# A change to a kernel

A Trainium2 kernel in Tile for eight cores. Each change is traced through the code before it is run; then its result is given, and at the end why.

## The inputs

From the reference program:

~~~python
kernel_name = 'mk_seq_postln_d1_jaxref_r4_318cc2'
_drawn_inputs = setup_float32
def setup_float32(seed: int=0):
    np.random.seed(seed)
    _w = jnp.asarray
    def _L0_attn_setup():
        import jax, jax.numpy as jnp
        import numpy as np
        key = jax.random.key(0)
        ks = jax.random.split(key, 5)
        B, S, D = (1, 1024, 512)
        H, Dh = (16, 128)
        scale = 1.0 / np.sqrt(D).astype(np.float32)
        return {'x': jax.random.normal(ks[0], (B, S, D), dtype=jnp.float32), 'W_K': jax.random.normal(ks[1], (H, Dh, D), dtype=jnp.float32) * scale, 'W_Q': jax.random.normal(ks[2], (H, Dh, D), dtype=jnp.float32) * scale, 'W_V': jax.random.normal(ks[3], (H, Dh, D), dtype=jnp.float32) * scale, 'W_O': jax.random.normal(ks[4], (D, H * Dh), dtype=jnp.float32) * scale}
    _L0_attn_in = _L0_attn_setup()
    def _L0_ffn_setup():
        import jax, jax.numpy as jnp
        import numpy as np
        B, T = (1, 128)
        DIM = 512
        MOE_INTER = 352
        N_EXPERTS = 64
        TOPK = 6
        N_SHARED = 2
        SHARED_INTER = N_SHARED * MOE_INTER
        CAPACITY = 128
        ROUTE_SCALE = 1.0
        key = jax.random.key(0)
        ks = jax.random.split(key, 8)
        def w(k, shape, fan_in):
            return jax.random.normal(k, shape, jnp.float32) * fan_in ** (-0.5)
        return {'x': jax.random.normal(ks[0], (B, T, DIM), jnp.float32), 'gate_w': w(ks[1], (N_EXPERTS, DIM), DIM), 'w1': w(ks[2], (N_EXPERTS, MOE_INTER, DIM), DIM), 'w2': w(ks[3], (N_EXPERTS, DIM, MOE_INTER), MOE_INTER), 'w3': w(ks[4], (N_EXPERTS, MOE_INTER, DIM), DIM), 'sw1': w(ks[5], (SHARED_INTER, DIM), DIM), 'sw2': w(ks[6], (DIM, SHARED_INTER), SHARED_INTER), 'sw3': w(ks[7], (SHARED_INTER, DIM), DIM)}
    _L0_ffn_in = _L0_ffn_setup()
    _d = {'L0_attn_x': _L0_attn_in['x'], 'L0_attn_W_K': _L0_attn_in['W_K'], 'L0_attn_W_Q': _L0_attn_in['W_Q'], 'L0_attn_W_V': _L0_attn_in['W_V'], 'L0_attn_W_O': _L0_attn_in['W_O'], 'L0_ffn_gate_w': _L0_ffn_in['gate_w'], 'L0_ffn_w1': _L0_ffn_in['w1'], 'L0_ffn_w2': _L0_ffn_in['w2'], 'L0_ffn_w3': _L0_ffn_in['w3'], 'L0_ffn_sw1': _L0_ffn_in['sw1'], 'L0_ffn_sw2': _L0_ffn_in['sw2'], 'L0_ffn_sw3': _L0_ffn_in['sw3']}
    _x0 = _d['L0_attn_x']
    _d['L0_attn_x'] = jax.random.normal(jax.random.fold_in(jax.random.key(0), 1), (1, 2048, 512), dtype=_x0.dtype)
    del _x0
    return _d
def setup_float32(seed=0):
    import zlib
    import numpy as np
    out = dict(_drawn_inputs(seed))
    spreads = {}
    factors = {}
    for name, (base, spread) in spreads.items():
        noise = np.random.default_rng([zlib.crc32(name.encode()), seed]).standard_normal(out[name].shape)
        drawn = base * np.exp(spread * noise) if base else spread * noise
        out[name] = jnp.asarray(drawn.astype(out[name].dtype))
    for name, factor in factors.items():
        out[name] = (out[name] * factor).astype(out[name].dtype)
    return out
def setup_inputs():
    return {k: jnp.asarray(v).astype(jnp.bfloat16) for k, v in setup_float32(0).items()}
~~~

## The kernel

This version passes the check below.

~~~python
import concourse.bass as bass
import concourse.tile as tile
from concourse import mybir
AX = ("core_a", "core_b", "hbm")
BF = mybir.dt.bfloat16
F32 = mybir.dt.float32
I32 = mybir.dt.int32
U32 = mybir.dt.uint32
ACT = mybir.ActivationFunctionType
OP = mybir.AluOpType
AXX = mybir.AxisListType.X
ET = mybir.EngineType
SAFE_LO, SAFE_HI = 1e-20, 1e30
RG = [list(range(8))]
def input_shard_spec():
    return {
        "L0_attn_W_K": (AX, None, None),
        "L0_attn_W_Q": (AX, None, None),
        "L0_attn_W_V": (AX, None, None),
        "L0_attn_W_O": (None, AX),
        "L0_ffn_w1": (AX, None, None),
        "L0_ffn_w2": (AX, None, None),
        "L0_ffn_w3": (AX, None, None),
        "L0_ffn_sw1": (AX, None),
        "L0_ffn_sw3": (AX, None),
        "L0_ffn_sw2": (None, AX),
    }
def kernel(tc, ins, outs):
    nc = tc.nc
    x = ins["L0_attn_x"]
    x = x[0, :, :]
    out = outs[0][0, :, :]
    WK, WQ, WV, WO = (ins["L0_attn_W_" + s] for s in "KQVO")
    GW, W1, W2, W3, SW1, SW2, SW3 = (
        ins["L0_ffn_" + s] for s in ("gate_w", "w1", "w2", "w3", "sw1", "sw2", "sw3")
    )
    pid = nc.partition_id()
    from contextlib import ExitStack
    with ExitStack() as st:
        cst = st.enter_context(tc.tile_pool(name="cst", bufs=1))
        ps_b = st.enter_context(tc.tile_pool(name="ps_b", bufs=4, space=bass.MemoryType.PSUM))
        ps_z = st.enter_context(tc.tile_pool(name="ps_z", bufs=4, space=bass.MemoryType.PSUM))
        dr = st.enter_context(tc.tile_pool(name="dr", bufs=1, space=bass.MemoryType.DRAM))
        wk = st.enter_context(tc.tile_pool(name="wk", bufs=1))
        wn = st.enter_context(tc.tile_pool(name="wn", bufs=3))
        pp = st.enter_context(tc.tile_pool(name="pp", bufs=4))
        ident = cst.tile([128, 128], BF, name="ident")
        nc.gpsimd.memset(ident[:], 1.0)
        nc.gpsimd.affine_select(out=ident[:], in_=ident[:], compare_op=OP.is_equal, fill=0.0, base=0,
                                pattern=[[-1, 128]], channel_multiplier=1)
        evac_n = [0]
        def evac(o, i):
            evac_n[0] += 1
            if evac_n[0] % 2:
                nc.vector.tensor_copy(o, i)
            else:
                nc.scalar.copy(o, i)
        wq_ns = []
        for j, W in enumerate((WQ, WK, WV)):
            wq_ns.append(wn.tile([128, 2, 512], BF, name="wq_n%d" % j, tag="a1"))
            (nc.scalar if j % 2 == 0 else nc.sync).dma_start(out=wq_ns[j][:], in_=W.rearrange("h p d -> p h d"))
        x_sbs = [cst.tile([128, 8, 512], BF, name="x_sb%d" % i, tag="big%d" % i) for i in range(2)]
        for j in range(8):
            (nc.scalar if j % 2 else nc.sync).dma_start(out=x_sbs[j // 4][:, 2 * (j % 4):2 * (j % 4) + 2, :],
                              in_=x[256 * j:256 * (j + 1), :].rearrange("(t p) d -> p t d", p=128))
        wo_n = wn.tile([128, 4, 256], BF, name="wo_n", tag="a3")
        nc.scalar.dma_start(out=wo_n[:], in_=WO.rearrange("(a p) f -> p a f", p=128))
        s1_n = wn.tile([88, 2, 512], BF, name="s1_n", tag="a3")
        nc.scalar.dma_start(out=s1_n[:, 0, :], in_=SW1[:, :])
        nc.scalar.dma_start(out=s1_n[:, 1, :], in_=SW3[:, :])
        s2_n = wn.tile([128, 4, 88], BF, name="s2_n", tag="a2")
        nc.scalar.dma_start(out=s2_n[:], in_=SW2.rearrange("(a p) f -> p a f", p=128))
        gw_n = wn.tile([64, 512], BF, name="gw_n", tag="a2")
        nc.scalar.dma_start(out=gw_n[:], in_=GW[:, :])
        x_own = cst.tile([128, 2, 512], BF, name="x_own", tag="x_own")
        for c in range(2):
            nc.sync.dma_start(out=x_own[:, c, :], in_=x[bass.ds(pid * 128 + c * 1024, 128), :])
        Xd = dr.tile([2048, 512], BF, name="Xd")
        Pd = dr.tile([2176, 512], BF, name="Pd")
        triu = cst.tile([128, 128], BF, name="triu")
        nc.gpsimd.memset(triu[:], 1.0)
        nc.gpsimd.affine_select(out=triu[:], in_=triu[:], compare_op=OP.is_ge, fill=0.0, base=0,
                                pattern=[[1, 128]], channel_multiplier=-1)
        mhalf = cst.tile([128, 1], F32, name="mhalf")
        nc.gpsimd.memset(mhalf[:], -0.5)
        onef = cst.tile([128, 1], F32, name="onef")
        nc.gpsimd.memset(onef[:], 1.0)
        ones = cst.tile([128, 128], BF, name="ones")
        nc.gpsimd.memset(ones[:], 1.0)
        io16 = cst.tile([128, 16], F32, name="io16")
        nc.gpsimd.iota(io16[:], pattern=[[1, 16]], base=0, channel_multiplier=0, allow_small_or_imprecise_dtypes=True)
        tok2 = cst.tile([128, 2], F32, name="tok2")
        nc.gpsimd.iota(tok2[:], pattern=[[1, 2]], base=0, channel_multiplier=2, allow_small_or_imprecise_dtypes=True)
        qpos = cst.tile([128, 16], F32, name="qpos")
        nc.gpsimd.iota(qpos[:], pattern=[[128, 16]], base=0, channel_multiplier=1, allow_small_or_imprecise_dtypes=True)
        t256 = cst.tile([128, 8, 64], BF, name="t256")
        nc.gpsimd.iota(t256[:], pattern=[[256, 8], [0, 64]], base=0, channel_multiplier=0, allow_small_or_imprecise_dtypes=True)
        dump = cst.tile([128, 1], F32, name="dump")
        nc.gpsimd.iota(dump[:], pattern=[[0, 1]], base=2048, channel_multiplier=1, allow_small_or_imprecise_dtypes=True)
        bd = cst.tile([128, 8, 8], F32, name="bd")
        nc.gpsimd.memset(bd[:], 1.0)
        nc.gpsimd.affine_select(out=bd[:], in_=bd[:], compare_op=OP.is_ge, fill=0.0, base=0,
                                pattern=[[-16, 8], [0, 8]], channel_multiplier=1)
        nc.gpsimd.affine_select(out=bd[:], in_=bd[:], compare_op=OP.is_ge, fill=0.0, base=15,
                                pattern=[[16, 8], [0, 8]], channel_multiplier=-1)
        hm = cst.tile([128, 16], F32, name="hm")
        nc.gpsimd.memset(hm[:], 0.0)
        for e in range(8):
            nc.gpsimd.affine_select(out=hm[:], in_=hm[:], compare_op=OP.not_equal, fill=1.0, base=-16 * e,
                                    pattern=[[-1, 16]], channel_multiplier=1)
        wT = cst.tile([128, 3, 4, 256], BF, name="wT")
        for j in range(3):
            t = ps_b.tile([128, 4, 256], BF, name="tr", tag="b")
            for h in range(2):
                for dk in range(4):
                    nc.tensor.transpose(t[:, dk, h * 128:(h + 1) * 128], wq_ns[j][:, h, dk * 128:(dk + 1) * 128], ident[:])
            evac(wT[:, j, :, :], t[:])
        xTs = [cst.tile([128, 4, 1024], BF, name="xT%d" % i, tag="big%d" % (2 + i)) for i in range(2)]
        def xpose(tt):
            t = ps_b.tile([128, 4, 256], BF, name="tr", tag="b")
            for a in range(2):
                for dk in range(4):
                    nc.tensor.transpose(t[:, dk, a * 128:(a + 1) * 128], x_sbs[tt // 4][:, 2 * (tt % 4) + a, dk * 128:(dk + 1) * 128], ident[:])
            evac(xTs[tt // 4][:, :, (tt % 4) * 256:(tt % 4 + 1) * 256], t[:])
        qT = cst.tile([128, 2, 2048], BF, name="qT", tag="big5")
        kT = cst.tile([128, 2, 2048], BF, name="kT", tag="big6")
        v1 = cst.tile([128, 16, 2, 129], BF, name="v1", tag="big7")
        nc.vector.memset(v1[:, :, :, 128:129], 1.0)
        def qkv(g):
            for j, dst in ((0, qT), (1, kT)):
                for h in range(2):
                    m = ps_b.tile([128, 512], F32, name="mm", tag="b")
                    for dk in range(4):
                        nc.tensor.matmul(m[:], lhsT=wT[:, j, dk, h * 128:(h + 1) * 128],
                                         rhs=xTs[g // 2][:, dk, (g % 2) * 512:(g % 2 + 1) * 512], start=dk == 0, stop=dk == 3)
                    evac(dst[:, h, g * 512:(g + 1) * 512], m[:])
            for tp in range(2):
                m = ps_b.tile([128, 2, 256], F32, name="mm", tag="b")
                for a in range(2):
                    t = g * 4 + tp * 2 + a
                    for dk in range(4):
                        nc.tensor.matmul(m[:, a, :], lhsT=xTs[t // 8][:, dk, (t % 8) * 128:(t % 8 + 1) * 128], rhs=wT[:, 2, dk, :],
                                         start=dk == 0, stop=dk == 3)
                t0 = g * 4 + tp * 2
                evac(v1[:, t0:t0 + 2, :, 0:128], m[:].rearrange("p a (h e) -> p a h e", h=2))
        SC = 1.0 / float(128.0) ** 0.5
        zTs = [cst.tile([128, 8, 2, 128], BF, name="zT%d" % c, tag="zT%d" % c) for c in range(2)]
        rsums = [cst.tile([128, 2, 8], F32, name="rsum%d" % c) for c in range(2)]
        flags = {}
        def guard_flag(c):
            ok = wk.tile([128, 2, 16], F32, name="ok")
            okc = wk.tile([128, 1], F32, name="okc")
            rs = rsums[c][:].rearrange("p h t -> p (h t)")
            nc.vector.tensor_scalar(ok[:, 0, :], rs, SAFE_LO, None, op0=OP.is_ge)
            nc.vector.scalar_tensor_tensor(ok[:, 1, :], rs, SAFE_HI, ok[:, 0, :], op0=OP.is_le, op1=OP.mult, accum_out=okc[:])
            m = ps_b.tile([128, 512], F32, name="mm", tag="b")
            nc.tensor.matmul(m[0:1, 0:1], lhsT=okc[:], rhs=onef[:], start=True, stop=True)
            flags[c] = cst.tile([1, 1], I32, name="cnt%d" % c)
            nc.vector.tensor_copy(flags[c][:], m[0:1, 0:1])
        def guard(c):
            v = nc.values_load(flags[c][:], min_val=0, max_val=2048)
            with tc.If(v < 2048):
                for h in range(2):
                    with tc.For_i(0, 8, 1) as qt:
                        safe_attn(c, h, qt)
        def safe_attn(c, h, qt):
            nch = 2 * c + 2
            mx = wk.tile([128, 4], F32, name="mx")
            nb = wk.tile([128, 1], F32, name="nb")
            thr = wk.tile([128, 1], F32, name="thr")
            nc.vector.tensor_copy(thr[:], qpos[:, bass.ds(qt + c * 8, 1)])
            rm = wk.tile([128, 2, 512], F32, name="rm", tag="zr")
            r, mk = rm[:, 0, :], rm[:, 1, :]
            def scores(j):
                s = ps_b.tile([128, 512], F32, name="s", tag="b")
                nc.tensor.matmul(s[:], lhsT=qT[:, h, bass.ds(qt * 128 + c * 1024, 128)], rhs=kT[:, h, j * 512:(j + 1) * 512],
                                 start=True, stop=True)
                nc.gpsimd.iota(mk, pattern=[[1, 512]], base=j * 512, channel_multiplier=0, allow_small_or_imprecise_dtypes=True)
                nc.vector.tensor_scalar(mk, mk, thr[:], -3e38, op0=OP.is_gt, op1=OP.mult)
                nc.vector.tensor_tensor(r, s[:], mk, op=OP.add)
            for j in range(nch):
                scores(j)
                nc.vector.tensor_reduce(mx[:, j:j + 1], r, axis=AXX, op=OP.max)
            nc.vector.tensor_reduce(nb[:], mx[:, 0:nch], axis=AXX, op=OP.max)
            z = ps_z.tile([128, 2, 256], F32, name="z", tag="z")
            for j in range(nch):
                scores(j)
                nc.vector.tensor_scalar(r, r, nb[:], None, op0=OP.subtract)
                P = pp.tile([128, 512], BF, name="P")
                nc.scalar.activation(P[:], r, ACT.Exp, scale=SC)
                t = ps_b.tile([128, 4, 128], BF, name="tr", tag="b")
                for a in range(4):
                    nc.tensor.transpose(t[:, a, :], P[:, a * 128:(a + 1) * 128], ident[:])
                PT = pp.tile([128, 512], BF, name="P")
                nc.vector.tensor_copy(PT[:], t[:].rearrange("p a q -> p (a q)"))
                for a in range(4):
                    k = 4 * j + a
                    nc.tensor.matmul(z[:, 0, 0:129], lhsT=PT[:, a * 128:(a + 1) * 128], rhs=v1[:, k, h, :],
                                     start=k == 0, stop=k == 4 * nch - 1)
            nc.vector.reciprocal(nb[:], z[:, 0, 128:129])
            zn = pp.tile([128, 512], BF, name="P")
            nc.vector.tensor_scalar(zn[:, 0:128], z[:, 0, 0:128], nb[:], None, op0=OP.mult)
            t = ps_b.tile([128, 4, 128], BF, name="tr", tag="b")
            nc.tensor.transpose(t[:, 0, :], zn[:, 0:128], ident[:])
            nc.vector.tensor_copy(zTs[c][:, bass.ds(qt, 1), h, :], t[:, 0:1, :])
        def attn(g, h):
            c = g // 2
            zz = [ps_z.tile([128, 2, 256], F32, name="z", tag="z") for _ in range(2)]
            kts = list(range(4 * g, 4 * g + 4)) + list(range(4 * g))
            for kt in kts:
                off = max(0, kt - 4 * g) * 128
                s = ps_b.tile([128, 512], F32, name="s", tag="b")
                nc.tensor.matmul(s[:, off:512], lhsT=kT[:, h, kt * 128:(kt + 1) * 128],
                                 rhs=qT[:, h, g * 512 + off:(g + 1) * 512], start=True, stop=True)
                P = pp.tile([128, 512], BF, name="P")
                nc.scalar.activation(P[:, off:512], s[:, off:512], ACT.Exp, scale=SC)
                if kt >= 4 * g:
                    nc.gpsimd.affine_select(out=P[:, off:off + 128], in_=P[:, off:off + 128], compare_op=OP.is_ge,
                                            fill=0.0, base=0, pattern=[[1, 128]], channel_multiplier=-1)
                for qt in range(off // 128, 4):
                    last = kts[-1] if g > 0 else 4 * g + qt
                    nc.tensor.matmul(zz[qt // 2][:, qt % 2, 0:129], lhsT=P[:, qt * 128:(qt + 1) * 128], rhs=v1[:, kt, h, :],
                                     start=kt == 4 * g and qt % 2 == 0, stop=kt == last, skip_group_check=True)
            zn = wk.tile([128, 4, 128], BF, name="zn", bufs=2)
            for i in range(2):
                rec = wk.tile([128, 2], F32, name="rec", bufs=2)
                rs = rsums[c][:, h, (g % 2) * 4 + 2 * i:(g % 2) * 4 + 2 * i + 2]
                nc.vector.tensor_copy(rs, zz[i][:, :, 128])
                nc.vector.reciprocal(rec[:], rs)
                nc.vector.tensor_tensor(zn[:, 2 * i:2 * i + 2, :], zz[i][:, :, 0:128],
                                        rec[:].unsqueeze(2).to_broadcast([128, 2, 128]), op=OP.mult)
            t = ps_b.tile([128, 4, 128], BF, name="tr", tag="b")
            for qt in range(4):
                nc.tensor.transpose(t[:, qt, :], zn[:, qt, :], ident[:])
            r0 = (g % 2) * 4
            nc.vector.tensor_copy(zTs[c][:, r0:r0 + 4, h, :], t[:])
        for tt in range(4):
            xpose(tt)
        for g in range(2):
            qkv(g)
        pk = cst.tile([128, 2240], BF, name="pk", tag="pk")
        nc.gpsimd.memset(pk[:, 1728:2240], 0.0)
        for a2 in range(1):
            t = ps_b.tile([128, 2, 512], BF, name="tr", tag="b")
            for h in range(2):
                for a in range(4):
                    nc.tensor.transpose(t[:, h, a * 128:(a + 1) * 128], wo_n[:, a, h * 128:(h + 1) * 128], ident[:])
            evac(pk[:, 0:1024].rearrange("p (h d) -> p h d", h=2), t[:])
            t = ps_b.tile([128, 2, 4, 88], BF, name="tr", tag="b")
            for w in range(2):
                for dk in range(4):
                    nc.tensor.transpose(t[:, w, dk, :], s1_n[:, w, dk * 128:(dk + 1) * 128], ident[0:88, 0:88])
            evac(pk[:, 1024:1728].rearrange("p (w k i) -> p w k i", w=2, k=4), t[:])
            t = ps_b.tile([128, 512], BF, name="tr", tag="b")
            for a in range(4):
                nc.tensor.transpose(t[0:88, a * 128:(a + 1) * 128], s2_n[:, a, :], ident[:])
            evac(pk[0:88, 1728:2240], t[0:88, :])
        wpk = cst.tile([128, 8, 2240], BF, name="wpk", tag="wpk")
        with tc.collective(replica_groups=RG, shared_outs=[wpk[:]], sems=1, stream="w") as cc:
            inc = cc.remote_dma_broadcast_einops(wpk[:], pk[:], remote_sem=cc.sems[0], repeat="R p f -> S p R f")
            cc.wait_inc(cc.sems[0], inc, acquire=[wpk[:]])
        gwT = cst.tile([128, 4, 64], BF, name="gwT")
        t = ps_b.tile([128, 4, 64], BF, name="tr", tag="b")
        for dk in range(4):
            nc.tensor.transpose(t[:, dk, :], gw_n[:, dk * 128:(dk + 1) * 128], ident[0:64, 0:64])
        evac(gwT[:], t[:])
        x1 = cst.tile([128, 2, 512], F32, name="x1", tag="pk")
        x1T = cst.tile([128, 4, 2, 128], BF, name="x1T")
        ABs = []
        Ms = []
        def layernorm(dst, src, tag):
            stt = wk.tile([128, 6], F32, name="st")
            nc.vector.bn_stats(stt[:], src)
            mv = wk.tile([128, 2], F32, name="mv")
            nc.vector.bn_aggr(mv[:], stt[:])
            rs = wk.tile([128, 1], F32, name="rs")
            nc.vector.tensor_scalar(rs[:], mv[:, 1:2], 1e-5, None, op0=OP.add)
            nc.gpsimd.tensor_tensor(rs[:], rs[:], mhalf[:], op=OP.pow)
            nc.vector.tensor_scalar(dst, src, mv[:, 0:1], rs[:], op0=OP.subtract, op1=OP.mult)
        zrs = {}
        def send_z(c):
            zr = zrs[c] = wk.tile([128, 8, 2, 128], BF, name="zr")
            with tc.collective(replica_groups=RG, shared_outs=[zr[:]], sems=1, stream="z%d" % c) as cc:
                inc = cc.remote_dma_broadcast_einops(
                    zr[:].rearrange("p r h t -> p r (h t)"), zTs[c][:].rearrange("p s h t -> p s (h t)"),
                    remote_sem=cc.sems[0], rearrange="R p S f -> S p R f")
                cc.wait_inc(cc.sems[0], inc, acquire=[zr[:]])
        xbs = {}
        def oproj(c):
            zr = zrs[c]
            m = ps_b.tile([128, 512], F32, name="mm", tag="b")
            for s in range(8):
                for h in range(2):
                    nc.tensor.matmul(m[:], lhsT=zr[:, s, h, :], rhs=wpk[:, s, h * 512:(h + 1) * 512],
                                     start=s == 0 and h == 0, stop=s == 7 and h == 1)
            r = wk.tile([128, 512], F32, name="res")
            nc.vector.tensor_tensor(r[:], m[:], x_own[:, c, :], op=OP.add)
            layernorm(x1[:, c, :], r[:], "a%d" % c)
            xb = xbs[c] = wk.tile([128, 512], BF, name="xb")
            nc.vector.tensor_copy(xb[:], x1[:, c, :])
            with tc.collective(replica_groups=RG, shared_outs=[Xd[:]], sems=1, stream="x%d" % c) as cc:
                inc = cc.remote_dma_broadcast_einops(
                    Xd[:].rearrange("(r p c) f -> p r c f", p=128, c=2)[:, :, c, :], xb[:],
                    remote_sem=cc.sems[0], repeat="R p f -> S p R f", exact_deps=True)
                cc.wait_inc(cc.sems[0], inc, acquire=[Xd[:]])
        Ges = {}
        def router(c):
            xb = xbs[c]
            t = ps_b.tile([128, 4, 128], BF, name="tr", tag="b")
            for dk in range(4):
                nc.tensor.transpose(t[:, dk, :], xb[:, dk * 128:(dk + 1) * 128], ident[:])
            nc.scalar.copy(x1T[:, :, c, :], t[:])
            m = ps_b.tile([128, 512], F32, name="mm", tag="b")
            for dk in range(4):
                nc.tensor.matmul(m[:, 0:64], lhsT=x1T[:, dk, c, :], rhs=gwT[:, dk, :], start=dk == 0, stop=dk == 3)
            lg = wk.tile([128, 64], F32, name="lg")
            nc.vector.tensor_copy(lg[:], m[:, 0:64])
            t8 = wk.tile([128, 8], F32, name="t8")
            nc.vector.max(t8[:], lg[:])
            nm = wk.tile([128, 1], F32, name="nm")
            nc.vector.tensor_scalar(nm[:], t8[:, 0:1], -1.0, None, op0=OP.mult)
            ex = wk.tile([128, 64], F32, name="ex")
            sm = wk.tile([128, 1], F32, name="sm")
            nc.scalar.activation(ex[:], lg[:], ACT.Exp, bias=nm[:], accum_out=sm[:])
            rc = wk.tile([128, 1], F32, name="rc")
            nc.vector.reciprocal(rc[:], sm[:])
            nc.vector.tensor_scalar(ex[:], ex[:], rc[:], 1e-30, op0=OP.mult, op1=OP.max)
            G = wk.tile([128, 64], BF, name="G")
            nc.vector.scalar_tensor_tensor(G[:], lg[:], t8[:, 5:6], ex[:], op0=OP.is_ge, op1=OP.mult)
            m = ps_b.tile([128, 512], BF, name="tr", tag="b")
            nc.tensor.transpose(m[0:64, 0:128], G[:], ident[:])
            GT = wk.tile([64, 128], BF, name="GT")
            nc.vector.tensor_copy(GT[:], m[0:64, 0:128])
            Ge = Ges[c] = wk.tile([8, 8, 128], BF, name="Ge")
            with tc.collective(replica_groups=RG, shared_outs=[Ge[:]], sems=1, stream="g%d" % c) as cc:
                inc = cc.remote_dma_broadcast_einops(Ge[:], GT[:], remote_sem=cc.sems[0],
                                                     rearrange="R (S e) t -> S e R t")
                cc.wait_inc(cc.sems[0], inc, acquire=[Ge[:]])
        def slots(c):
            Ge = Ges[c]
            m = ps_b.tile([128, 512], BF, name="tr", tag="b")
            for T in range(8):
                nc.tensor.transpose(m[:, T * 8:(T + 1) * 8], Ge[:, T, :], ident[0:8, 0:8])
            M = cst.tile([128, 64], BF, name="M%d" % c)
            nc.vector.tensor_scalar(M[:], m[:, 0:64], 0.0, None, op0=OP.is_gt)
            Gt = wk.tile([128, 64], F32, name="Gt")
            nc.scalar.copy(Gt[:], m[:, 0:64])
            Ms.append(M)
            m = ps_b.tile([128, 512], F32, name="mm", tag="b")
            first = True
            if c == 1:
                for T in range(8):
                    nc.tensor.matmul(m[:, 0:64], lhsT=ones[:], start=first, stop=False, skip_group_check=True,
                                     rhs=Ms[0][:, T * 8:(T + 1) * 8].unsqueeze(1).to_broadcast([128, 8, 8]))
                    first = False
            nc.tensor.matmul(m[:, 0:64], lhsT=triu[:], rhs=M[:], start=first, stop=False, skip_group_check=True)
            for T in range(7):
                k = 7 - T
                nc.tensor.matmul(m[:, (T + 1) * 8:64], lhsT=ones[:], start=False, stop=T == 6, skip_group_check=True,
                                 rhs=M[:, T * 8:(T + 1) * 8].unsqueeze(1).to_broadcast([128, k, 8]))
            pf = wk.tile([128, 64], F32, name="pf")
            nc.vector.tensor_scalar(pf[:], M[:], -4096.0, 4095.0, op0=OP.mult, op1=OP.add)
            pi = wk.tile([128, 64], I32, name="pi")
            nc.vector.tensor_tensor(pi[:], pf[:], m[:, 0:64], op=OP.add)
            hi = wk.tile([128, 64], I32, name="hi")
            lo = wk.tile([128, 64], I32, name="lo")
            nc.vector.tensor_scalar(lo[:], pi[:], 7, None, op0=OP.bitwise_and)
            nc.vector.tensor_scalar(hi[:], pi[:], 3, None, op0=OP.arith_shift_right)
            B = wk.tile([128, 8, 4, 64], BF, name="B%d" % c, bufs=1)
            B0 = B[:, :, 0, :].rearrange("p t (e l) -> p t e l", e=8)
            nc.vector.tensor_tensor(B0, lo[:].rearrange("p (t e) -> p t e", t=8).unsqueeze(3).to_broadcast([128, 8, 8, 8]),
                                    io16[:, 0:8].unsqueeze(1).unsqueeze(1).to_broadcast([128, 8, 8, 8]), op=OP.is_equal)
            A = wk.tile([128, 64, 16], BF, name="A%d" % c, bufs=1)
            nc.vector.tensor_tensor(A[:], hi[:].unsqueeze(2).to_broadcast([128, 64, 16]),
                                    io16[:].unsqueeze(1).to_broadcast([128, 64, 16]), op=OP.is_equal)
            nc.vector.tensor_scalar(B[:, :, 1, :], B[:, :, 0, :], tok2[:, c:c + 1], None, op0=OP.mult)
            nc.vector.tensor_tensor(B[:, :, 2, :], B[:, :, 0, :], t256[:], op=OP.mult)
            nc.vector.tensor_tensor(B[:, :, 3, :].rearrange("p t (e l) -> p t e l", e=8), B0,
                                    Gt[:].rearrange("p (t e) -> p t e", t=8).unsqueeze(3).to_broadcast([128, 8, 8, 8]), op=OP.mult)
            ABs.append((A, B))
        zero = wk.tile([128, 512], BF, name="xg", bufs=8)
        nc.gpsimd.memset(zero[:], 0.0)
        nc.sync.dma_start(out=Pd[:].rearrange("(a p) f -> p a f", p=128),
                          in_=zero[:].unsqueeze(1).to_broadcast([128, 17, 512]))
        w13T, w2T = {}, {}
        def wexp(e):
            a1 = wn.tile([128, 2, 2, 512], BF, name="a1")
            a3 = wn.tile([96, 2, 512], BF, name="a3")
            a2 = wn.tile([128, 4, 352], BF, name="a2")
            for w, W in enumerate((W1, W3)):
                nc.sync.dma_start(out=a1[:, w, :, :], in_=W[e, 0:256, :].rearrange("(a p) d -> p a d", p=128))
                nc.sync.dma_start(out=a3[:, w, :], in_=W[e, 256:352, :])
            nc.sync.dma_start(out=a2[:], in_=W2[e].rearrange("(a p) i -> p a i", p=128))
            tE = cst.tile([128, 4352], BF, name="wE%d" % e, tag="big%d" % e)
            t13 = tE[:, 0:2816].rearrange("p (w k i) -> p w k i", w=2, k=4)
            t2 = tE[:, 2816:4352].rearrange("p (c d) -> p c d", c=3)
            for w in range(2):
                t = ps_b.tile([128, 4, 256], BF, name="tr", tag="b")
                for a in range(2):
                    for dk in range(4):
                        nc.tensor.transpose(t[:, dk, a * 128:(a + 1) * 128], a1[:, w, a, dk * 128:(dk + 1) * 128], ident[:])
                evac(t13[:, w, :, 0:256], t[:])
            t = ps_b.tile([128, 2, 4, 96], BF, name="tr", tag="b")
            for w in range(2):
                for dk in range(4):
                    nc.tensor.transpose(t[:, w, dk, :], a3[:, w, dk * 128:(dk + 1) * 128], ident[0:96, 0:96])
            evac(t13[:, :, :, 256:352], t[:])
            t = ps_b.tile([128, 2, 512], BF, name="tr", tag="b")
            for ic in range(2):
                for a in range(4):
                    nc.tensor.transpose(t[:, ic, a * 128:(a + 1) * 128], a2[:, a, ic * 128:(ic + 1) * 128], ident[:])
            evac(t2[:, 0:2, :], t[:])
            t = ps_b.tile([128, 512], BF, name="tr", tag="b")
            for a in range(4):
                nc.tensor.transpose(t[0:96, a * 128:(a + 1) * 128], a2[:, a, 256:352], ident[:])
            evac(t2[0:96, 2, :], t[0:96, :])
            w13T[e] = t13
            w2T[e] = t2
        base = cst.tile([128, 2, 512], F32, name="base", tag="zT1")
        hs = cst.tile([88, 8, 256], BF, name="hs", tag="zT0")
        def shared_h(s):
            m1 = ps_b.tile([128, 512], F32, name="mm", tag="b")
            for w in range(2):
                for dk in range(4):
                    o = 1024 + w * 352 + dk * 88
                    nc.tensor.matmul(m1[0:88, w * 256:(w + 1) * 256], lhsT=wpk[:, s, o:o + 88],
                                     rhs=x1T[:, dk, :, :].rearrange("p c t -> p (c t)"), start=dk == 0, stop=dk == 3)
            sg = wk.tile([88, 256], F32, name="sg", bufs=2)
            nc.scalar.activation(sg[:], m1[0:88, 0:256], ACT.Silu)
            nc.vector.tensor_tensor(hs[:, s, :], sg[:], m1[0:88, 256:512], op=OP.mult)
        for h in range(2):
            for g in range(2):
                attn(g, h)
        guard_flag(0)
        for tt in range(4, 8):
            xpose(tt)
        qkv(2)
        guard(0)
        send_z(0)
        qkv(3)
        oproj(0)
        attn(2, 0)
        router(0)
        attn(2, 1)
        slots(0)
        attn(3, 0)
        attn(3, 1)
        guard_flag(1)
        guard(1)
        send_z(1)
        wexp(0)
        wexp(1)
        wexp(2)
        oproj(1)
        wexp(3)
        router(1)
        wexp(4)
        slots(1)
        for i in range(4):
            shared_h(i)
        m = ps_b.tile([128, 512], F32, name="mm", tag="b")
        n = 0
        for c in range(2):
            A, B = ABs[c]
            for T in range(8):
                nc.tensor.matmul(m[:, 0:256], lhsT=A[:, T * 8:(T + 1) * 8, :].rearrange("p e h -> p (e h)"),
                                 rhs=B[:, T, :, :].rearrange("p v l -> p (v l)"), start=n == 0, stop=n == 15)
                n += 1
        Dm = wk.tile([128, 4, 8, 8], F32, name="Dm", bufs=1)
        nc.vector.tensor_tensor(Dm[:], m[:, 0:256].rearrange("p (v e l) -> p v e l", v=4, e=8),
                                bd[:].unsqueeze(1).to_broadcast([128, 4, 8, 8]), op=OP.mult)
        D = wk.tile([128, 4, 8], F32, name="D", bufs=1)
        nc.vector.tensor_reduce(D[:], Dm[:].rearrange("p v e l -> p v l e"), axis=AXX, op=OP.add)
        L = wk.tile([128, 4, 16, 8], F32, name="L", bufs=1, tag="res")
        nc.vector.tensor_tensor(L[:], D[:].unsqueeze(2).to_broadcast([128, 4, 16, 8]),
                                hm[:].unsqueeze(1).unsqueeze(3).to_broadcast([128, 4, 16, 8]), op=OP.mult)
        m = ps_b.tile([128, 512], F32, name="mm", tag="b")
        for v in range(4):
            nc.tensor.matmul(m[:, v * 8:(v + 1) * 8], lhsT=L[:, v, :, :].rearrange("p h l -> p (h l)"),
                             rhs=bd[:, :, 0], start=True, stop=True)
        S = cst.tile([128, 4, 8], F32, name="S")
        nc.vector.tensor_copy(S[:].rearrange("p v e -> p (v e)"), m[:, 0:32])
        idf = wk.tile([128, 8], F32, name="idf")
        nc.vector.tensor_tensor(idf[:], S[:, 1, :], S[:, 2, :], op=OP.add)
        idg = cst.tile([128, 8], U32, name="idg")
        nc.vector.tensor_copy(idg[:], idf[:])
        nv = wk.tile([128, 8], F32, name="nv")
        nc.vector.tensor_scalar(nv[:], S[:, 0, :], -1.0, 1.0, op0=OP.mult, op1=OP.add)
        ids = cst.tile([128, 8], U32, name="ids")
        nc.vector.scalar_tensor_tensor(ids[:], nv[:], dump[:], idf[:], op0=OP.mult, op1=OP.add)
        xgs = []
        for e in range(8):
            xg = wk.tile([128, 512], BF, name="xg", bufs=8)
            nc.gpsimd.indirect_dma_start(out=xg[:], out_offset=None, in_=Xd[:],
                                         in_offset=bass.IndirectOffsetOnAxis(ap=idg[:, e:e + 1], axis=0))
            xgs.append(xg)
        for i in range(4, 8):
            shared_h(i)
        for c in range(2):
            m = ps_b.tile([128, 512], F32, name="mm", tag="b")
            for s in range(8):
                nc.tensor.matmul(m[:], lhsT=hs[:, s, c * 128:(c + 1) * 128], rhs=wpk[0:88, s, 1728:2240],
                                 start=s == 0, stop=s == 7)
            nc.vector.tensor_tensor(base[:, c, :], m[:], x1[:, c, :], op=OP.add)
        for e in range(5, 8):
            wexp(e)
        for e in range(8):
            xg = xgs[e]
            t = ps_b.tile([128, 4, 128], BF, name="tr", tag="b")
            for dk in range(4):
                nc.tensor.transpose(t[:, dk, :], xg[:, dk * 128:(dk + 1) * 128], ident[:])
            xe = wk.tile([128, 4, 128], BF, name="xe", bufs=2)
            nc.vector.tensor_copy(xe[:], t[:])
            h1 = ps_b.tile([128, 3, 128], F32, name="s", tag="b")
            h3 = ps_b.tile([128, 3, 128], F32, name="s", tag="b")
            for w, hh in enumerate((h1, h3)):
                for ic in range(3):
                    n = 128 if ic < 2 else 96
                    for dk in range(4):
                        nc.tensor.matmul(hh[0:n, ic, :], lhsT=w13T[e][:, w, dk, ic * 128:ic * 128 + n], rhs=xe[:, dk, :],
                                         start=dk == 0, stop=dk == 3)
            sg = wk.tile([128, 3, 128], F32, name="sge", bufs=2)
            hT = wk.tile([128, 3, 128], BF, name="hT", bufs=2)
            for (a, b, n) in ((0, 2, 128), (2, 3, 96)):
                nc.scalar.activation(sg[0:n, a:b, :], h1[0:n, a:b, :], ACT.Silu)
                nc.vector.tensor_tensor(hT[0:n, a:b, :], sg[0:n, a:b, :], h3[0:n, a:b, :], op=OP.mult)
            m = ps_b.tile([128, 512], F32, name="mm", tag="b")
            for ic in range(3):
                n = 128 if ic < 2 else 96
                nc.tensor.matmul(m[:], lhsT=hT[0:n, ic, :], rhs=w2T[e][0:n, ic, :], start=ic == 0, stop=ic == 2)
            y = wk.tile([128, 512], BF, name="y", bufs=3)
            nc.scalar.mul(y[:], m[:], S[:, 3, e:e + 1])
            nc.gpsimd.indirect_dma_start(out=Pd[:], out_offset=bass.IndirectOffsetOnAxis(ap=ids[:, e:e + 1], axis=0),
                                         in_=y[:], in_offset=None, compute_op=OP.add)
        pro = cst.tile([128, 9, 1024], BF, name="pro", tag="wpk")
        pr = pro[:, 8, :]
        with tc.collective(replica_groups=RG, shared_outs=[pr], shared_ins=[Pd[0:2048, :]], sems=1, stream="p") as cc:
            inc = cc.remote_dma_broadcast_einops(
                pr, Pd[0:2048, :].rearrange("(s p c) f -> (s p) (c f)", p=128, c=2),
                remote_sem=cc.sems[0], reduce="R (S p) f -> S p f", op=OP.add)
            cc.wait_inc(cc.sems[0], inc, acquire=[pr], acquire_for_writing=[Pd[0:2048, :]])
        ob = cst.tile([128, 1024], BF, name="ob", tag="x_own")
        for c in range(2):
            r = wk.tile([128, 512], F32, name="res")
            nc.vector.tensor_tensor(r[:], pr[:, c * 512:(c + 1) * 512], base[:, c, :], op=OP.add)
            layernorm(ob[:, c * 512:(c + 1) * 512], r[:], "f%d" % c)
        oe = pro[:, 0:8, :]
        with tc.collective(replica_groups=RG, shared_outs=[oe], sems=1, stream="o") as cc:
            inc = cc.remote_dma_broadcast_einops(oe, ob[:], remote_sem=cc.sems[0], repeat="R p f -> S p R f")
            cc.wait_inc(cc.sems[0], inc, acquire=[oe])
        for c in range(2):
            nc.sync.dma_start(out=out[c * 1024:(c + 1) * 1024, :].rearrange("(r p) f -> p r f", p=128),
                              in_=oe[:, :, c * 512:(c + 1) * 512])
~~~

## The check

Each version is built for the chip and then run in the instruction-level simulator with its race detector on. The run must end, and the outputs must be finite and agree with the reference within bounds. A version can fail by a data race, a semaphore race, a deadlock, NaN or inf, wrong values, a read of memory that it has not written, or a refusal by the build. The simulator fills memory that was never written with NaN and refuses most reads of bytes that still belong to an earlier tile. Tile gives a tile its slot at its first write; tiles of one tag take their slots in the order in which the code first writes them, while other ready work may be reordered; a deadlock over slots is found when the kernel is built.

## Change 1, to the kernel above

~~~diff
--- before.py
+++ after.py
@@ -1,6 +1,8 @@
 import concourse.bass as bass
 import concourse.tile as tile
 from concourse import mybir
+from concourse.kernels.custom_comms.operand import get_peer_info
+from concourse.libnrt import ArmIdentity, PhysicalAddress, logical_to_physical_core_id
 AX = ("core_a", "core_b", "hbm")
 BF = mybir.dt.bfloat16
 F32 = mybir.dt.float32
@@ -25,6 +27,17 @@
         "L0_ffn_sw3": (AX, None),
         "L0_ffn_sw2": (None, AX),
     }
+def root_routes():
+    routes, incs = {}, {}
+    for k in range(128):
+        arm = ArmIdentity(k, n=128)
+        rank = arm.logical % 8
+        root = logical_to_physical_core_id(arm.logical - rank)
+        peer = get_peer_info(arm.pa, PhysicalAddress.from_phys(root))
+        routes[k] = (rank, peer)
+        if rank:
+            incs[root] = incs.get(root, 0) + bin(peer.peer_dma_mask).count("1")
+    return routes, incs
 def kernel(tc, ins, outs):
     nc = tc.nc
     x = ins["L0_attn_x"]
@@ -35,6 +48,7 @@
         ins["L0_ffn_" + s] for s in ("gate_w", "w1", "w2", "w3", "sw1", "sw2", "sw3")
     )
     pid = nc.partition_id()
+    send_to, incs = root_routes()
     from contextlib import ExitStack
     with ExitStack() as st:
         cst = st.enter_context(tc.tile_pool(name="cst", bufs=1))
@@ -502,52 +516,84 @@
                 nc.tensor.matmul(m[:], lhsT=hs[:, s, c * 128:(c + 1) * 128], rhs=wpk[0:88, s, 1728:2240],
                                  start=s == 0, stop=s == 7)
             nc.vector.tensor_tensor(base[:, c, :], m[:], x1[:, c, :], op=OP.add)
-        for e in range(5, 8):
-            wexp(e)
-        for e in range(8):
-            xg = xgs[e]
+        xes, hhs = {}, {}
+        def exp_in(e):
             t = ps_b.tile([128, 4, 128], BF, name="tr", tag="b")
             for dk in range(4):
-                nc.tensor.transpose(t[:, dk, :], xg[:, dk * 128:(dk + 1) * 128], ident[:])
-            xe = wk.tile([128, 4, 128], BF, name="xe", bufs=2)
-            nc.vector.tensor_copy(xe[:], t[:])
-            h1 = ps_b.tile([128, 3, 128], F32, name="s", tag="b")
-            h3 = ps_b.tile([128, 3, 128], F32, name="s", tag="b")
-            for w, hh in enumerate((h1, h3)):
+                nc.tensor.transpose(t[:, dk, :], xgs[e][:, dk * 128:(dk + 1) * 128], ident[:])
+            xes[e] = wk.tile([128, 4, 128], BF, name="xe", bufs=3)
+            nc.vector.tensor_copy(xes[e][:], t[:])
+        def exp_up(e):
+            hh = [ps_z.tile([128, 3, 128], F32, name="hh", tag="z") for _ in range(2)]
+            for w in range(2):
                 for ic in range(3):
                     n = 128 if ic < 2 else 96
                     for dk in range(4):
-                        nc.tensor.matmul(hh[0:n, ic, :], lhsT=w13T[e][:, w, dk, ic * 128:ic * 128 + n], rhs=xe[:, dk, :],
+                        nc.tensor.matmul(hh[w][0:n, ic, :], lhsT=w13T[e][:, w, dk, ic * 128:ic * 128 + n], rhs=xes[e][:, dk, :],
                                          start=dk == 0, stop=dk == 3)
             sg = wk.tile([128, 3, 128], F32, name="sge", bufs=2)
             hT = wk.tile([128, 3, 128], BF, name="hT", bufs=2)
             for (a, b, n) in ((0, 2, 128), (2, 3, 96)):
-                nc.scalar.activation(sg[0:n, a:b, :], h1[0:n, a:b, :], ACT.Silu)
-                nc.vector.tensor_tensor(hT[0:n, a:b, :], sg[0:n, a:b, :], h3[0:n, a:b, :], op=OP.mult)
+                nc.scalar.activation(sg[0:n, a:b, :], hh[0][0:n, a:b, :], ACT.Silu)
+                nc.vector.tensor_tensor(hT[0:n, a:b, :], sg[0:n, a:b, :], hh[1][0:n, a:b, :], op=OP.mult)
+            hhs[e] = hT
+        def exp_down(e):
             m = ps_b.tile([128, 512], F32, name="mm", tag="b")
             for ic in range(3):
                 n = 128 if ic < 2 else 96
-                nc.tensor.matmul(m[:], lhsT=hT[0:n, ic, :], rhs=w2T[e][0:n, ic, :], start=ic == 0, stop=ic == 2)
+                nc.tensor.matmul(m[:], lhsT=hhs[e][0:n, ic, :], rhs=w2T[e][0:n, ic, :], start=ic == 0, stop=ic == 2)
             y = wk.tile([128, 512], BF, name="y", bufs=3)
             nc.scalar.mul(y[:], m[:], S[:, 3, e:e + 1])
             nc.gpsimd.indirect_dma_start(out=Pd[:], out_offset=bass.IndirectOffsetOnAxis(ap=ids[:, e:e + 1], axis=0),
                                          in_=y[:], in_offset=None, compute_op=OP.add)
+        with tc.manual_schedule(engines={ET.PE}):
+            exp_in(0)
+            exp_in(1)
+            exp_up(0)
+            for e in range(8):
+                if e + 5 < 8:
+                    wexp(e + 5)
+                if e + 2 < 8:
+                    exp_in(e + 2)
+                if e + 1 < 8:
+                    exp_up(e + 1)
+                exp_down(e)
         pro = cst.tile([128, 9, 1024], BF, name="pro", tag="wpk")
-        pr = pro[:, 8, :]
-        with tc.collective(replica_groups=RG, shared_outs=[pr], shared_ins=[Pd[0:2048, :]], sems=1, stream="p") as cc:
-            inc = cc.remote_dma_broadcast_einops(
-                pr, Pd[0:2048, :].rearrange("(s p c) f -> (s p) (c f)", p=128, c=2),
-                remote_sem=cc.sems[0], reduce="R (S p) f -> S p f", op=OP.add)
-            cc.wait_inc(cc.sems[0], inc, acquire=[pr], acquire_for_writing=[Pd[0:2048, :]])
+        pr, oe = pro[:, 8, :], pro[:, 0:8, :]
         ob = cst.tile([128, 1024], BF, name="ob", tag="x_own")
-        for c in range(2):
-            r = wk.tile([128, 512], F32, name="res")
-            nc.vector.tensor_tensor(r[:], pr[:, c * 512:(c + 1) * 512], base[:, c, :], op=OP.add)
-            layernorm(ob[:, c * 512:(c + 1) * 512], r[:], "f%d" % c)
-        oe = pro[:, 0:8, :]
-        with tc.collective(replica_groups=RG, shared_outs=[oe], sems=1, stream="o") as cc:
-            inc = cc.remote_dma_broadcast_einops(oe, ob[:], remote_sem=cc.sems[0], repeat="R p f -> S p R f")
-            cc.wait_inc(cc.sems[0], inc, acquire=[oe])
-        for c in range(2):
-            nc.sync.dma_start(out=out[c * 1024:(c + 1) * 1024, :].rearrange("(r p) f -> p r f", p=128),
-                              in_=oe[:, :, c * 512:(c + 1) * 512])
+        Pv = Pd[0:2048, :].rearrange("(s h p c) f -> h s p (c f)", s=8, h=2, c=2)
+        with tc.collective(replica_groups=RG, shared_outs=[pr], shared_ins=[Pd[0:2048, :]], sems=2, stream="p") as cc:
+            for hf in range(2):
+                pp_ = pr[64 * hf:64 * hf + 64, :]
+                inc = cc.remote_dma_broadcast_einops(pp_, Pv[hf], remote_sem=cc.sems[hf], reduce="R S p f -> S p f", op=OP.add)
+                cc.wait_inc(cc.sems[hf], inc, acquire=[pp_], acquire_for_writing=[Pd[0:2048, :]])
+        with tc.collective(replica_groups=RG, shared_outs=[oe], sems=2, stream="o") as cc:
+            for hf in range(2):
+                P = slice(64 * hf, 64 * hf + 64)
+                rr = wk.tile([128, 2, 512], F32, name="rr", tag="zr")
+                st2 = wk.tile([128, 2, 6], F32, name="st2", bufs=2)
+                mv2 = wk.tile([128, 2, 2], F32, name="mv2", bufs=2)
+                rs2 = wk.tile([128, 2], F32, name="rs2", bufs=2)
+                nb2 = wk.tile([128, 2], F32, name="nb2", bufs=2)
+                nc.vector.tensor_tensor(rr[P], pr[P].rearrange("p (c f) -> p c f", c=2), base[P], op=OP.add)
+                for c in range(2):
+                    nc.vector.bn_stats(st2[P, c, :], rr[P, c, :])
+                    nc.vector.bn_aggr(mv2[P, c, :], st2[P, c, :])
+                nc.vector.tensor_scalar(rs2[P], mv2[P, :, 1], 1e-5, None, op0=OP.add)
+                nc.gpsimd.tensor_tensor(rs2[P], rs2[P], mhalf[P].to_broadcast([64, 2]), op=OP.pow)
+                nc.vector.scalar_tensor_tensor(nb2[P], mv2[P, :, 0], -1.0, rs2[P], op0=OP.mult, op1=OP.mult)
+                nc.vector.tensor_scalar(ob[P, 0:512], rr[P, 0, :], mv2[P, 0, 0:1], rs2[P, 0:1], op0=OP.subtract, op1=OP.mult)
+                nc.scalar.activation(ob[P, 512:1024], rr[P, 1, :], ACT.Identity, scale=rs2[P, 1:2], bias=nb2[P, 1:2])
+                for arm in tc.SwitchCoreId([ET.Pool, ET.SP, ET.Activation], n=128):
+                    rank, root = send_to[int(arm)]
+                    if rank:
+                        cc.remote_dma(oe[P, rank, :], ob[P, :], remote_sem=cc.sems[hf], pid=root.peer_pid,
+                                      routing_id=root.peer_routing_id, dma_engine_mask=root.peer_dma_mask)
+                    else:
+                        cc.wait_entry_barrier(synchronizes=[oe[P, :, :]])
+                        nc.gpsimd.tensor_copy(oe[P, 0, :], ob[P, :])
+                        cc.wait_inc(cc.sems[hf], incs[int(arm)], acquire=[oe[P, 1:8, :]])
+                        for c in range(2):
+                            (nc.sync if c else nc.scalar).dma_start(
+                                out=out[c * 1024:(c + 1) * 1024, :].rearrange("(r p) f -> p r f", p=128)[P],
+                                in_=oe[P, :, c * 512:(c + 1) * 512])
~~~

### Trace

1. The hunks in order.
 - Imports and `root_routes()`: a table of 128 arms giving (rank, route to the group's root), plus `incs`, the expected semaphore increments per root.
 - `send_to, incs = root_routes()` is called at the start of the kernel.
 - The expert loop is split into `exp_in`, `exp_up` and `exp_down`. The up products move from `ps_b` to `ps_z` (tag `z`), `xe` goes from 2 to 3 bufs, and `wexp(5..7)` moves inside a PE `manual_schedule`.
 - The reduce collective `p` splits into partition halves with two semaphores.
 - The final layernorm is rewritten per half: `rr` (tag `zr`), `st2`, `mv2`, `rs2`, `nb2`.
 - The all-gather of `ob` becomes a gather to rank 0, which alone writes `out`.

2. PSUM size and flags. `hh` is `[128, 3, 128]` F32, 1536 bytes, inside one 2048-byte bank. Tag `z` was already `[128,2,256]` F32, 2048 bytes, so `ps_z` keeps 4 banks and `ps_b` keeps 4, making 8. Does the `start=dk == 0` of `ic=1` destroy `ic=0`? The Trainium skill's PSUM page says that the first matmul clears bits, not data, over the bank and quadrants. `ic=0` has finished its four matmuls by then, so nothing adds to it again. For `ic=2`, 96 partitions are written and `(2, 3, 96)` reads 96. This closes.

3. Slot rotation under the fixed PE order.
 - Before the loop: in(0), in(1), up(0).
 - e=0: wexp(5), in(2), up(1), down(0). `xe` holds 0, 1, 2 in three slots. up(1) takes the other two `z` banks. `hT` 0 and 1 fill its two slots.
 - e=1: wexp(6), in(3), up(2), down(1). `xe` 3 reuses slot 0, read by up(0), already earlier on PE. up(2) reuses the banks of up(0), whose readers are ACT and DVE and wait on nothing later on PE. `hT` 2 needs down(0), which is earlier.
 - e=3: in(5), up(4), down(3). The weights of 4 come from the earlier `wexp(4)`.
 - e=4: up(5) reads `w13T[5]`, built at e=0.
 - e=7: only down(7).
 No slot request precedes its release in PE order, so there is no slot cycle.

4. Weight slots. `wexp(5)` writes `big5`, formerly `qT`; `big6` was `kT`; `big7` was `v1`. Their last readers are in `attn` and `safe_attn`, ahead of `send_z(1)` in program order. `a1`, `a2` and `a3` rotate over 3 bufs and are read only by transposes inside the same `wexp`. At most four `ps_b` tiles are live, each freed by an evacuation that needs no later PE work. This closes.

5. SBUF space, since `xe` and four tags grow, taking 32-byte padding.
 - `cst`: the eight `big` tags take 69632, `wpk` 35840, the two `zT` 8192, `wT` 6144, `pk` 4480, `x_own` and `x1T` 4096, and the small tiles 3520. The sum is 131904.
 - `wn`: 3 × (4096 + 2048 + 2816) = 26880. `pp`: 4096.
 - `wk` before: 47456. `xe` adds 1024; `st2` 128, `mv2`, `rs2` and `nb2` 64 each add 320. The sum is 48800. `rr` is 4096 bytes, equal to the `zr` slot.
 - Total: 211680. The Trainium skill's SBUF page gives about 208 KiB usable, leaving about 1,200 bytes. It fits, but coarser padding or hidden allocations could overrun it.

6. Reduce indices. The old row was `s*256 + p*2 + c`. The new view `(s h p c) -> h s p (c f)` has p of size 64: row `s*256 + h*128 + p*2 + c`, which is the old formula with partition `64h + p`. For h=1, p=0 it is `s*256+128`, old partition 64. The destination `pr[64:128]` agrees. Each half has its own semaphore, so neither wait can be met by the other half's increments.

7. Could `acquire_for_writing=[Pd[0:2048, :]]` after half 0 conflict with half 1 still reading `Pd`? No later line writes `Pd`; its last writers are the accumulating scatters before the collective. A wrongly early acquire would have no write to race. How the builder treats a second acquire is not printed.

8. Layernorm per half. `base[P]` and `pr[P]` reshaped are both `[64, 2, 512]` at the same start partition, 0 or 64. Chunk 0 uses `(x-mean)*rstd`; chunk 1 uses `scale=rstd, bias=-mean*rstd` through Identity, the same value by the skill's ScalarE formula. `nb2` is computed after `rs2` has been raised to the power. `mhalf[P].to_broadcast([64, 2])` matches `rs2[P]`, and GpSimd touches SBUF only. All reads of `st2`, `mv2` and `rr` stay on the written half. `rr` has one buffer: half 1's first write waits for half 0's ACT and DVE readers, which do not depend on half 1. This closes.

9. Slot of `oe`. `pro` shares tag `wpk`, read by `oproj`, `shared_h` and the `base` matmuls. Collective `p` takes the slot through `pr`, and collective `o` lists `oe` in `shared_outs`. Root calls `cc.wait_entry_barrier(synchronizes=[oe[P, :, :]])` before its local write. A sender makes no explicit barrier call; whether `remote_dma` includes one is not printed. A core's `p` reduction needs every peer's `Pd`, and root's scatter follows its expert work, though not necessarily its `base` matmuls, so that data alone would not prove root's `wpk` free.

10. Gather semaphores. Rank r sends `[64, 1024]` to `oe[P, r, :]`; seven senders per half target `sems[hf]` and root waits for `incs`, the sum of mask bit counts over those seven. Could half 1's arrivals satisfy half 0's wait? They go to `sems[1]`. The Trainium skill's DMA page describes one increment per participating engine; that the mask's bit count is the posted total is consistent with this, but the function is not printed. `incs` is keyed by `root`, a physical id, and read with `int(arm)`; `ArmIdentity(k)` having `.logical` and `.pa` suggests k is physical too.

11. Ordering at root. `oe[P, 0, :]` is written by a tracked GpSimd copy and `oe[P, 1:8, :]` is acquired by the wait; both precede the output DMAs. Can root's half-0 wait block half 1? Root's ACT may stall there, but the peers' half-0 sends need nothing from root's half 1. Half-1 writes of `ob` hit partitions 64–127 while half-0 sends read 0–63. No cycle and no overlap.

12. Output rows. `"(r p) f -> p r f"` cut by `[P]` gives `[64, 8, 512]`, matching `oe[P, :, c*512:...]`; two halves and two values of c cover all 2048 rows. Only root writes them, where all eight cores did. Whether the check reads the other cores' output is not printed; if it did, unwritten NaN would follow. `rank = arm.logical % 8` makes logical core 0 the writer, the natural core to read.

13. Weighing. No fault certain on every schedule was found. The open risks are output read from a non-root core, the increment count and sender barrier inside `remote_dma`, and the roughly 1,200 spare bytes. The riskiest new access is root's read of `oe[P, 1:8, :]`, closed by `cc.wait_inc(cc.sems[hf], incs[int(arm)], acquire=[oe[P, 1:8, :]])`. The forecast is a pass.

Verdict before the run: it passes the check (chance of passing: 68 in 100).

### Result

The version passed the check.

## Why change 1 passed

A near version read memory that it had not written, or went out of bounds:

~~~text
concourse.bass_interp.WorkerFailure: Worker process crashed during simulation: 2 (exit code 1), 3 (exit code 1), 4 (exit code 1), 5 (exit code 1), 6 (exit code 1), 7 (exit code 1), 8 (exit code 1)
Worker 2 raised RuntimeError: Attempt to read data for sbuf tensor pro_2999 (id: 334) accessed memory that's potentially conflicting with
- wpk_400 (line 272, id: 39)
(The other workers' errors are in this exception's `raised`, and on stderr.)
~~~

From that version to this one:

~~~diff
--- before.py
+++ after.py
@@ -585,5 +585,5 @@
                 nc.vector.tensor_scalar(ob[P, 0:512], rr[P, 0, :], mv2[P, 0, 0:1], rs2[P, 0:1], op0=OP.subtract, op1=OP.mult)
                 nc.scalar.activation(ob[P, 512:1024], rr[P, 1, :], ACT.Identity, scale=rs2[P, 1:2], bias=nb2[P, 1:2])
-                for arm in tc.SwitchCoreId([ET.Pool], n=128):
+                for arm in tc.SwitchCoreId([ET.Pool, ET.SP, ET.Activation], n=128):
                     rank, root = send_to[int(arm)]
                     if rank:
@@ -594,6 +594,6 @@
                         nc.gpsimd.tensor_copy(oe[P, 0, :], ob[P, :])
                         cc.wait_inc(cc.sems[hf], incs[int(arm)], acquire=[oe[P, 1:8, :]])
-                for c in range(2):
-                    (nc.sync if c else nc.scalar).dma_start(
-                        out=out[c * 1024:(c + 1) * 1024, :].rearrange("(r p) f -> p r f", p=128)[P],
-                        in_=oe[P, :, c * 512:(c + 1) * 512])
+                        for c in range(2):
+                            (nc.sync if c else nc.scalar).dma_start(
+                                out=out[c * 1024:(c + 1) * 1024, :].rearrange("(r p) f -> p r f", p=128)[P],
+                                in_=oe[P, :, c * 512:(c + 1) * 512])
~~~

The weakest place is the new output read. Peers now send their rows only to the group's root, so `oe` is filled on that core alone: `nc.gpsimd.tensor_copy(oe[P, 0, :], ob[P, :])` writes row 0, and `cc.wait_inc(cc.sems[hf], incs[int(arm)], acquire=[oe[P, 1:8, :]])` makes the root's later reads of rows 1 to 7 wait for the senders. On the other seven cores nothing writes `oe`. Its bytes lie in `pro`, which reuses the slot of `wpk`, and only `pr` is filled there.

The printed version places both output DMAs inside the `else` arm, and lists `ET.SP` and `ET.Activation` in the switch because they issue from `nc.sync` and `nc.scalar`. The near version left those DMAs after the switch, so every core ran them. Workers 2 to 8 crashed, seven in all, likely the seven non-root cores. The message names `pro_2999` read while the bytes still belong to `wpk_400`, which fits `in_=oe[P, :, c * 512:(c + 1) * 512]` on such a core.

The rule deciding it, that a read of an earlier tile's bytes is refused, comes from the check and the message. In the kernel before the change, the `repeat="R p f -> S p R f"` push filled `oe` on all eight cores. A run on a chip: not run.

The trace in hindsight. Step 11 holds: the copy and the acquire both precede the root's output DMAs. Step 12 saw that only the root writes `out`, yet left out why a non-root read would fail: its `oe` still holds `wpk` bytes. The recounts hold, 211680 bytes with about 1,200 spare among them. Steps 7, 9, 10 and 12 left points to unprinted lines. In this check the result settles the fit in memory, the announced count, the senders' entry ordering and the output being taken from the root. Step 7's doubt about the second acquire closes too: it only holds later writes of `Pd`, and no later line writes it.

To carry over. When an all-gather becomes a gather to one core, check that every read of the gathered buffer sits inside that core's arm, since on the other cores the bytes may still belong to the slot's earlier tile.
